# A change to a kernel

A Trainium2 kernel in Tile for eight cores. Each change is traced through the code before it is run; then its result is given, and at the end why.

## The inputs

From the reference program:

~~~python
kernel_name = 'mk_conv_attn_hybrid_d2_conv_nchw768_r2_1fb899'
~~~

The reference program's inputs, by name, type and shape, before any split over the cores:

~~~text
x: bfloat16 [8, 384, 32, 32]
L0_conv_conv_w: bfloat16 [384, 412]
L0_conv_conv_b: bfloat16 [384]
L1_attn_Wq: bfloat16 [384, 384]
L1_attn_Wk: bfloat16 [384, 384]
L1_attn_Wv: bfloat16 [384, 384]
L1_attn_Wo: bfloat16 [384, 384]
L1_attn_bo: bfloat16 [384]
L1_ffn_in_weight: bfloat16 [1536, 384]
L1_ffn_in_bias: bfloat16 [1536]
L1_ffn_out_weight: bfloat16 [1536, 384]
~~~

## The kernel

This version passes the check below.

~~~python
from contextlib import ExitStack
from concourse import mybir
import concourse.bass as bass
from concourse.libnrt import (
    PhysicalAddress,
    get_dma_mask_from_physical,
    logical_to_physical_core_id,
)
BF = mybir.dt.bfloat16
F32 = mybir.dt.float32
ALU = mybir.AluOpType
AF = mybir.ActivationFunctionType
AX = mybir.AxisListType
ET = mybir.EngineType
N = 1024
C = 384
NH = 12
HID = 1536
SCALE = 32 ** (-0.5)
QW = 256
SENDS = [(0, 512), (512, 256), (768, 256)]
def input_shard_spec():
    return {"x": (("core_a", "core_b", "hbm"), None, None, None)}
def _ap(view, offset, dims):
    return bass.AP(view.tensor, view.offset + offset, [list(view.ap[0])] + dims)
def kernel(tc, ins, outs):
    nc = tc.nc
    out = outs[0]
    pid = nc.sync.partition_id()
    x = ins["x"].rearrange("o (j p) h w -> (o p) j (h w)", p=128)
    V, S, G, PE, SP = nc.vector, nc.scalar, nc.gpsimd, nc.tensor, nc.sync
    with (
        tc.sbuf_pool(name="const", bufs=1) as cp,
        tc.sbuf_pool(name="acts", bufs=1) as ap_,
        tc.sbuf_pool(name="work", bufs=2) as wp,
        tc.sbuf_pool(name="pT", bufs=8) as pp,
        tc.psum_pool(name="ring", bufs=3) as rp,
        tc.psum_pool(name="acc", bufs=1) as accp,
        ExitStack() as es,
    ):
        def ring(dt=F32, name="ring"):
            return rp.tile([128, 2, 512 if dt == F32 else 1024], dt, name=name, tag="ring")
        tail = [False]
        def bank(tag, dt=F32):
            if tail[0] and tag == "fb":
                return ring(dt, "tb")[:, 0, :]
            return accp.tile([128, 512 if dt == F32 else 1024], dt, name=tag, tag=tag)
        pro = ExitStack()
        scr = pro.enter_context(tc.sbuf_pool(name="scr", bufs=1))
        S.preload_act_table_set("natural_log_exp_and_others")
        xs = scr.tile([128, 3, N], BF, name="xs")
        SP.dma_start(out=xs[:, 0], in_=x[:, 0])
        S.dma_start(out=xs[:, 1], in_=x[:, 1])
        SP.dma_start(out=xs[:, 2], in_=x[:, 2])
        wc_nat = scr.tile([128, 3, C + 28], BF, name="wc_nat")
        SP.dma_start(out=wc_nat[:], in_=ins["L0_conv_conv_w"].rearrange("(m p) c -> p m c", p=128))
        w_nat = {}
        for nm in ("Wq", "Wk", "Wv"):
            w_nat[nm] = scr.tile([128, 3, C], BF, name=f"{nm}_nat")
            SP.dma_start(out=w_nat[nm][:], in_=ins[f"L1_attn_{nm}"].rearrange("(m p) c -> p m c", p=128))
        bias_nat = cp.tile([18, 128], BF, name="bias_nat")
        SP.dma_start(out=bias_nat[0:3], in_=ins["L0_conv_conv_b"].rearrange("(m p) -> m p", p=128))
        SP.dma_start(out=bias_nat[3:6], in_=ins["L1_attn_bo"].rearrange("(m p) -> m p", p=128))
        SP.dma_start(out=bias_nat[6:18], in_=ins["L1_ffn_in_bias"].rearrange("(m p) -> m p", p=128))
        idf = scr.tile([128, 128], F32, name="idf")
        G.memset(idf[:], 0.0)
        G.affine_select(out=idf[:], in_=idf[:], pattern=[[-1, 128]], compare_op=ALU.not_equal,
                        fill=1.0, base=0, channel_multiplier=1)
        ident = cp.tile([128, 128], BF, name="ident")
        G.tensor_copy(out=ident[:], in_=idf[:])
        gind = scr.tile([128, 3, 32], F32, name="gind")
        G.memset(gind[:], 1.0 / 12)
        for j in range(3):
            G.affine_select(out=gind[:, j], in_=gind[:, j], pattern=[[-12, 32]], compare_op=ALU.is_ge,
                            fill=0.0, base=128 * j, channel_multiplier=1)
            G.affine_select(out=gind[:, j], in_=gind[:, j], pattern=[[12, 32]], compare_op=ALU.is_ge,
                            fill=0.0, base=11 - 128 * j, channel_multiplier=-1)
        gindT = scr.tile([32, C], F32, name="gindT")
        G.memset(gindT[:], 1.0)
        G.affine_select(out=gindT[:], in_=gindT[:], pattern=[[1, C]], compare_op=ALU.is_ge,
                        fill=0.0, base=0, channel_multiplier=-12)
        G.affine_select(out=gindT[:], in_=gindT[:], pattern=[[-1, C]], compare_op=ALU.is_ge,
                        fill=0.0, base=11, channel_multiplier=12)
        mean_w = cp.tile([128, 128], BF, name="mean_w")
        G.memset(mean_w[:], 1.0 / C)
        ones_w = cp.tile([128, 128], BF, name="ones_w")
        G.memset(ones_w[:], 1.0)
        mask = cp.tile([128, 32], BF, name="mask")
        maskf = cp.tile([128, 32], F32, name="maskf")
        G.memset(maskf[:], 0.0)
        for q in range(4):
            G.affine_select(out=maskf[:], in_=maskf[:], pattern=[[-1, 32]], compare_op=ALU.not_equal,
                            fill=1.0, base=-32 * q, channel_multiplier=1)
        G.tensor_copy(out=mask[:], in_=maskf[:])
        fpad = scr.tile([128, 3, 38, 38], BF, name="fpad")
        G.memset(fpad[:, :, 0:3, :], 0.0)
        G.memset(fpad[:, :, 35:38, :], 0.0)
        G.memset(fpad[:, :, 3:35, 0:3], 0.0)
        G.memset(fpad[:, :, 3:35, 35:38], 0.0)
        invf = scr.tile([28, 104 + N + 104], BF, name="invf")
        G.memset(invf[:, 0:104], 0.0)
        G.memset(invf[:, 104 + N:], 0.0)
        def transpose_w_pe(src):
            pt = ring(BF, "ptw")
            for m in range(3):
                for j in range(3):
                    col = (j % 2) * C + m * 128
                    PE.transpose(pt[:, j // 2, col:col + 128], src[:, m, j * 128:(j + 1) * 128], ident[:])
            return pt
        def ptw_a(dst, pt, cpy):
            cpy(out=dst[:, 0:2, :], in_=pt[:, 0, 0:2 * C].rearrange("p (j c) -> p j c", j=2))
        def ptw_b(dst, pt, cpy):
            cpy(out=dst[:, 2, :], in_=pt[:, 1, 0:C])
        def row_sums(w, m, rs):
            junk = wp.tile([128, C], BF, name="junk", tag="junk")
            S.activation(out=junk[:], in_=w[:, m, :], func=AF.Copy, scale=-1.0 / C, accum_out=rs[:, m:m + 1])
        ms = es.enter_context(tc.manual_schedule(engines={ET.PE, ET.Activation, ET.DVE}))
        st = wp.tile([128, 3, 2, 6], F32, name="st")
        mv = wp.tile([128, 3, 2], F32, name="mv")
        for j in (0, 2):
            for hh in range(2):
                V.bn_stats(out=st[:, j, hh, :], in_=xs[:, j, hh * 512:(hh + 1) * 512])
            V.bn_aggr(out=mv[:, j, :], in_=st[:, j].rearrange("p a b -> p (a b)"))
        junkx = scr.tile([128, N], BF, name="junkx")
        junky = scr.tile([128, N], BF, name="junky")
        S.activation(out=junkx[:], in_=xs[:, 1], func=AF.Square, scale=1.0 / 32, accum_out=mv[:, 1, 1:2])
        S.activation(out=junky[:], in_=xs[:, 1], func=AF.Copy, scale=1.0 / 1024, accum_out=mv[:, 1, 0:1])
        sq = wp.tile([128, 2], F32, name="sq")
        m02 = mv[:, 0:3:2, :]
        V.tensor_mul(out=sq[:], in0=m02[:, :, 0], in1=m02[:, :, 0])
        V.tensor_add(out=m02[:, :, 1], in0=m02[:, :, 1], in1=sq[:])
        wcT = scr.tile([128, 3, C], BF, name="wcT")
        ptw = transpose_w_pe(wc_nat)
        pg = bank("fb")
        for j in (1, 0, 2):
            PE.matmul(pg[0:32, 0:2], lhsT=gind[:, j, :], rhs=mv[:, j, :], start=(j == 1), stop=(j == 2))
        rsum = {}
        for nm in ("Wq", "Wk", "Wv"):
            rsum[nm] = cp.tile([128, 3], F32, name=f"rs{nm}")
        def center_w(nm):
            for m in range(3):
                G.tensor_scalar(out=w_nat[nm][:, m, :], in0=w_nat[nm][:, m, :], scalar1=rsum[nm][:, m:m + 1], scalar2=1.0,
                                op0=ALU.add, op1=ALU.mult)
        gs = wp.tile([32, 4], F32, name="gs")
        V.tensor_copy(out=gs[:, 0:2], in_=pg[0:32, 0:2])
        V.tensor_mul(out=gs[:, 2:3], in0=gs[:, 0:1], in1=gs[:, 0:1])
        V.scalar_tensor_tensor(out=gs[:, 2:3], in0=gs[:, 1:2], scalar=1e-5, in1=gs[:, 2:3], op0=ALU.add, op1=ALU.subtract)
        ptw_b(wcT, ptw, V.tensor_copy)
        for m in range(3):
            row_sums(w_nat["Wq"], m, rsum["Wq"])
        S.activation(out=gs[:, 3:4], in_=gs[:, 2:3], func=AF.Ln)
        ab = wp.tile([32, 2], F32, name="ab")
        S.activation(out=ab[:, 0:1], in_=gs[:, 3:4], func=AF.Exp, scale=-0.5)
        V.scalar_tensor_tensor(out=ab[:, 1:2], in0=gs[:, 0:1], scalar=-1.0, in1=ab[:, 0:1], op0=ALU.mult, op1=ALU.mult)
        for m in range(3):
            row_sums(w_nat["Wk"], m, rsum["Wk"])
        ptw_a(wcT, ptw, V.tensor_copy)
        center_w("Wq")
        ptq = transpose_w_pe(w_nat["Wq"])
        wT = {nm: cp.tile([128, 3, C], BF, name=f"{nm}T") for nm in ("Wq", "Wk", "Wv")}
        center_w("Wk")
        pg2 = bank("pvden")
        for j in range(3):
            PE.matmul(pg2[:, 2 * j:2 * j + 2], lhsT=gindT[:, j * 128:(j + 1) * 128], rhs=ab[:], start=True, stop=True)
        abc = wp.tile([128, 3, 2], F32, name="abc")
        V.tensor_copy(out=abc[:], in_=pg2[:, 0:6].rearrange("p (j t) -> p j t", t=2))
        biasT = cp.tile([128, 18], F32, name="biasT")
        pb = bank("fb", BF)
        PE.transpose(pb[:, 0:18], bias_nat[:], ident[0:18, 0:18])
        wccT = scr.tile([28, C], BF, name="wccT")
        pb2 = bank("pvden", BF)
        for m in range(3):
            PE.transpose(pb2[0:28, m * 128:(m + 1) * 128], wc_nat[:, m, C:C + 28], ident[:])
        S.copy(out=biasT[:], in_=pb[:, 0:18])
        S.copy(out=wccT[:], in_=pb2[0:28, 0:C])
        f2 = scr.tile([128, 3, N], BF, name="f2")
        fin = fpad[:, :, 3:35, 3:35]
        for j in range(3):
            V.tensor_scalar(out=fin[:, j], in0=xs[:, j].rearrange("p (r c) -> p r c", c=32), scalar1=abc[:, j, 0:1],
                            scalar2=abc[:, j, 1:2], op0=ALU.mult, op1=ALU.add)
        for j in range(2):
            S.activation(out=f2[:, j], in_=xs[:, j], func=AF.Square, scale=abc[:, j, 0:1], bias=abc[:, j, 1:2])
        for m in range(3):
            junkv = wp.tile([128, C], BF, name="junkv", tag="junkv")
            V.tensor_scalar(out=junkv[:], in0=w_nat["Wv"][:, m, :], scalar1=-1.0 / C, scalar2=None, op0=ALU.mult, op1=ALU.add,
                            accum_out=rsum["Wv"][:, m:m + 1])
        center_w("Wv")
        V.tensor_mul(out=f2[:, 2].rearrange("p (r c) -> p r c", c=32), in0=fin[:, 2], in1=fin[:, 2])
        gsb = scr.tile([128, 8, 266], BF, name="gsb")
        dg = scr.tile([128, 8, 28, 32], BF, name="dg")
        t16 = scr.tile([128, 8, 28, 16], BF, name="t16")
        t8 = scr.tile([128, 8, 28, 8], BF, name="t8")
        t4 = scr.tile([128, 8, 28, 4], BF, name="t4")
        mk = mask[:]
        def gram(bb):
            pgm = ring(F32, "pgm")
            b0 = 2 * bb
            for b2 in range(2):
                for j in range(3):
                    for q in range(4):
                        r = 4 * (b0 + b2) + q
                        PE.matmul(pgm[32 * q:32 * q + 32, b2, 0:266], lhsT=fpad[:, j, 3 + r, 3:35],
                                  rhs=fpad[:, j, r:r + 7, :].rearrange("p a b -> p (a b)"),
                                  start=(j == 0), stop=(j == 2), tile_position=(0, 32 * q))
            S.copy(out=gsb[:, b0:b0 + 2, :], in_=pgm[:, :, 0:266])
        def pick(E, bb):
            b0 = 2 * bb
            gv = gsb[:, b0:b0 + 2]
            for fam, (off, step) in enumerate(((0, 39), (3, 38), (6, 37), (3 * 38, 1))):
                E.tensor_mul(out=dg[:, b0:b0 + 2, fam * 7:(fam + 1) * 7, :],
                             in0=_ap(gv, off, [[266, 2], [step, 7], [1, 32]]),
                             in1=_ap(mk, 0, [[0, 2], [0, 7], [1, 32]]))
        def tree(E, bb):
            b0 = 2 * bb
            E.tensor_add(out=t16[:, b0:b0 + 2], in0=dg[:, b0:b0 + 2, :, 0:16], in1=dg[:, b0:b0 + 2, :, 16:32])
            E.tensor_add(out=t8[:, b0:b0 + 2], in0=t16[:, b0:b0 + 2, :, 0:8], in1=t16[:, b0:b0 + 2, :, 8:16])
            E.tensor_add(out=t4[:, b0:b0 + 2], in0=t8[:, b0:b0 + 2, :, 0:4], in1=t8[:, b0:b0 + 2, :, 4:8])
        gram(0)
        gram(1)
        ptw_a(wT["Wq"], ptq, S.copy)
        ptw_b(wT["Wq"], ptq, S.copy)
        pn = ring(F32, "pn")
        for hh in range(2):
            for j in range(3):
                PE.matmul(pn[0:28, hh, :], lhsT=ones_w[:, 0:28], rhs=f2[:, j, hh * 512:(hh + 1) * 512], start=(j == 0), stop=(j == 2))
        gram(2)
        gram(3)
        lnt = scr.tile([28, N], F32, name="lnt")
        pick(G, 3)
        pick(V, 0)
        tree(V, 0)
        V.tensor_scalar_max(out=lnt[:], in0=pn[0:28].rearrange("p a b -> p (a b)"), scalar1=1e-24)
        pick(V, 1)
        tree(V, 1)
        pick(V, 2)
        tree(V, 2)
        S.activation(out=lnt[:], in_=lnt[:], func=AF.Ln)
        S.activation(out=invf[:, 104:104 + N], in_=lnt[:], func=AF.Exp, scale=-0.5)
        invs = scr.tile([28, N], BF, name="invs")
        iv = invf[0:1, :]
        for fam, (off, step) in enumerate(((-99, 33), (-96, 32), (-93, 31), (-3, 1))):
            SP.dma_start(out=invs[7 * fam:7 * fam + 7, :],
                         in_=bass.AP(iv.tensor, iv.offset + 104 + off, [list(iv.ap[0]), [step, 7], [1, N]]))
        wo_nat = cp.tile([128, 3, C], BF, name="Wo_nat")
        SP.dma_start(out=wo_nat[:], in_=ins["L1_attn_Wo"].rearrange("(m p) c -> p m c", p=128))
        win_nat = cp.tile([128, 12, C], BF, name="win_nat")
        SP.dma_start(out=win_nat[:], in_=ins["L1_ffn_in_weight"].rearrange("(m p) c -> p m c", p=128))
        wout = cp.tile([128, 12, C], BF, name="wout")
        SP.dma_start(out=wout[:], in_=ins["L1_ffn_out_weight"].rearrange("(m p) c -> p m c", p=128))
        t = ap_.tile([128, 3, N], BF, name="t")
        for nm in ("Wk", "Wv"):
            ptq = transpose_w_pe(w_nat[nm])
            ptw_a(wT[nm], ptq, S.copy)
            ptw_b(wT[nm], ptq, S.copy)
        pcA, pcB, pcC = ring(F32, "pcA"), ring(F32, "pcB"), ring(F32, "pcC")
        pcD = bank("fb")
        pcv = {(0, 0): pcA[:, 0, :], (1, 0): pcA[:, 1, :], (0, 1): pcB[:, 0, :], (1, 1): pcB[:, 1, :],
               (2, 0): pcC[:, 0, :], (2, 1): pcD[:]}
        def conv_f(m, hh):
            for j in range(3):
                PE.matmul(pcv[m, hh], lhsT=wcT[:, j, m * 128:(m + 1) * 128],
                          rhs=fpad[:, j, 3 + 16 * hh:19 + 16 * hh, 3:35], start=(j == 0), stop=False)
            if m == 2:
                PE.matmul(pcv[m, hh], lhsT=ident[:], rhs=xs[:, m, hh * 512:(hh + 1) * 512], start=False, stop=False)
        for m, hh in ((0, 0), (1, 0), (2, 0), (0, 1), (1, 1), (2, 1)):
            conv_f(m, hh)
        V.tensor_mul(out=invs[:], in0=invs[:], in1=invf[:, 104:104 + N])
        tree(V, 3)
        corrT = scr.tile([28, N], BF, name="corrT")
        tsq = scr.tile([128, 3, N], BF, name="tsq")
        for hh in range(2):
            pc = bank("pvden")
            hs = slice(hh * 512, (hh + 1) * 512)
            for b in range(4 * hh, 4 * hh + 4):
                for q in range(4):
                    PE.matmul(pc[0:28, (b % 4) * 128:(b % 4 + 1) * 128], lhsT=t4[:, b, :, q], rhs=ident[:],
                              start=(q == 0), stop=(q == 3))
            V.tensor_mul(out=corrT[:, hs], in0=pc[0:28, :], in1=invs[:, hs])
            for m in (2, 0, 1):
                PE.matmul(pcv[m, hh], lhsT=wccT[:, m * 128:(m + 1) * 128], rhs=corrT[:, hs], start=False, stop=True)
            S.activation(out=t[:, 2, hs], in_=pcv[2, hh], func=AF.Identity, bias=biasT[:, 2:3])
            for m in (0, 1):
                V.scalar_tensor_tensor(out=t[:, m, hs], in0=pcv[m, hh], scalar=biasT[:, m:m + 1],
                                       in1=xs[:, m, hs], op0=ALU.add, op1=ALU.add)
            V.tensor_mul(out=tsq[:, 2, hs], in0=t[:, 2, hs], in1=t[:, 2, hs])
            for m in (0, 1):
                S.activation(out=tsq[:, m, hs], in_=t[:, m, hs], func=AF.Square)
        def ln_stats(pm, p2, src, srcsq):
            for j in range(3):
                PE.matmul(pm, lhsT=mean_w[:], rhs=src(j), start=(j == 0), stop=(j == 2))
            for j in range(3):
                PE.matmul(p2, lhsT=mean_w[:], rhs=srcsq(j), start=(j == 0), stop=(j == 2))
        def ln_var(pm, p2, w, mu_sq):
            mu = wp.tile([128, w], F32, name="ln_mu", tag=f"ln_mu{w}")
            mu_sq(mu[:], pm)
            V.scalar_tensor_tensor(out=mu[:], in0=p2, scalar=1e-5, in1=mu[:], op0=ALU.add, op1=ALU.subtract)
            V.tensor_scalar_max(out=mu[:], in0=mu[:], scalar1=1e-5)
            return mu
        def ln_rstd(dst, mu):
            S.activation(out=mu[:], in_=mu[:], func=AF.Ln)
            S.activation(out=dst, in_=mu[:], func=AF.Exp, scale=-0.5)
        def sq_act(o, i):
            S.activation(out=o, in_=i, func=AF.Square)
        def sq_dve(o, i):
            V.tensor_copy(out=o, in_=i)
            G.tensor_mul(out=o, in0=o, in1=o)
        rstd = ap_.tile([128, N], BF, name="rstd")
        qT = ap_.tile([128, 3, N], BF, name="qT")
        kT = ap_.tile([128, 3, N], BF, name="kT")
        vv = ap_.tile([128, 8, C], BF, name="vv")
        rT = wp.tile([128, 8], F32, name="rT")
        def proj_qk(dst, nm, m, hh, ps):
            hs = slice(hh * 512, (hh + 1) * 512)
            for j in range(3):
                PE.matmul(ps, lhsT=wT[nm][:, j, m * 128:(m + 1) * 128], rhs=t[:, j, hs], start=(j == 0), stop=(j == 2))
            V.tensor_mul(out=dst[:, m, hs], in0=ps, in1=rstd[:, hs])
        def mm_v(b, ps):
            for j in range(3):
                PE.matmul(ps, lhsT=t[:, j, b * 128:(b + 1) * 128], rhs=wT["Wv"][:, j, :], start=(j == 0), stop=(j == 2))
        def ev_v(b, ps, E):
            if E is S:
                S.activation(out=vv[:, b, :], in_=ps, func=AF.Copy, scale=rT[:, b:b + 1])
            else:
                V.tensor_scalar(out=vv[:, b, :], in0=ps, scalar1=rT[:, b:b + 1], scalar2=None, op0=ALU.mult)
        def rstd_cols(hh, pr):
            for b in range(4 * hh, 4 * hh + 4):
                PE.matmul(pr[:, b:b + 1], lhsT=rstd[0:1, b * 128:(b + 1) * 128], rhs=ones_w[0:1, 0:1], start=True, stop=True)
            V.tensor_copy(out=rT[:, 4 * hh:4 * hh + 4], in_=pr[:, 4 * hh:4 * hh + 4])
        h0, h1 = slice(0, 512), slice(512, 1024)
        pms = ring(F32, "pms")
        ln_stats(pms[:, 0, :], pms[:, 1, :], lambda j: t[:, j, h0], lambda j: tsq[:, j, h0])
        pm_, p2_ = bank("pvden"), bank("fb")
        ps = ring(F32, "pqk")
        for nm, o in (("Wk", ps[:, 0, :]), ("Wq", ps[:, 1, :])):
            for j in range(3):
                PE.matmul(o, lhsT=wT[nm][:, j, 0:128], rhs=t[:, j, h0], start=(j == 0), stop=(j == 2))
        mu0 = ln_var(pms[:, 0, :], pms[:, 1, :], 512, sq_act)
        ln_stats(pm_[:], p2_[:], lambda j: t[:, j, h1], lambda j: tsq[:, j, h1])
        ln_rstd(rstd[:, h0], mu0)
        V.tensor_mul(out=kT[:, 0, h0], in0=ps[:, 0, :], in1=rstd[:, h0])
        V.tensor_mul(out=qT[:, 0, h0], in0=ps[:, 1, :], in1=rstd[:, h0])
        o_sb = ap_.tile([128, 3, N], BF, name="o_sb")
        t2 = ap_.tile([128, 3, N], BF, name="t2")
        n2 = ap_.tile([128, 3, N], BF, name="n2")
        winT = cp.tile([128, 3, HID], BF, name="winT")
        WoT = cp.tile([128, 3, C], BF, name="WoT")
        def scores(c, g, kp):
            units = []
            for hp in range(2):
                units.append(ring(F32, "s"))
            for k2 in range(2):
                kb = 2 * kp + k2
                for h in range(4):
                    PE.matmul(units[h // 2][:, h % 2, k2 * QW:(k2 + 1) * QW],
                              lhsT=kT[32 * h:32 * h + 32, g, kb * 128:(kb + 1) * 128],
                              rhs=qT[32 * h:32 * h + 32, g, c * QW:(c + 1) * QW], start=True, stop=True,
                              tile_position=(32 * h, 0))
            return units
        def exps(units):
            pts = []
            for u in units:
                pt = pp.tile([128, 2, 2, QW], BF, name="pt", tag="pt")
                S.activation(out=pt[:].rearrange("p h k q -> p h (k q)"), in_=u[:], func=AF.Exp, scale=SCALE)
                pts.append(pt)
            return pts
        def pvden(acc, g, kp, pts):
            for k2 in range(2):
                kb = 2 * kp + k2
                for h in range(4):
                    PE.matmul(acc[32 * h:32 * h + 32, 0:QW], lhsT=vv[:, kb, (4 * g + h) * 32:(4 * g + h + 1) * 32],
                              rhs=pts[h // 2][:, h % 2, k2, :], start=(kb == 0), stop=False, tile_position=(0, 32 * h))
                for h in range(4):
                    PE.matmul(acc[32 * h:32 * h + 32, QW:2 * QW], lhsT=ones_w[:, 0:32],
                              rhs=pts[h // 2][:, h % 2, k2, :], start=False, stop=(kb == 7), tile_position=(0, 32 * h))
        def normalise(acc, c, g, last):
            if last:
                rec = wp.tile([128, QW], F32, name="rec", tag="rec")
                S.activation(out=rec[:], in_=acc[:, QW:2 * QW], func=AF.Ln)
                S.activation(out=rec[:], in_=rec[:], func=AF.Exp, scale=-1.0)
                V.tensor_mul(out=o_sb[:, g, c * QW:(c + 1) * QW], in0=acc[:, 0:QW], in1=rec[:])
                return
            pd = wp.tile([128, 2 * QW], F32, name="pd", tag="pd")
            V.tensor_copy(out=pd[:], in_=acc[:])
            def part(k):
                d = pd[:, QW + k * 128:QW + (k + 1) * 128]
                V.reciprocal(out=d, in_=d)
                G.tensor_mul(out=o_sb[:, g, c * QW + k * 128:c * QW + (k + 1) * 128], in0=pd[:, k * 128:(k + 1) * 128], in1=d)
            later.extend([lambda: part(0), lambda: part(1)])
        def fill_proj():
            items = [(kT, "Wk", 1, 0), 4, 5, (qT, "Wq", 1, 0), 6, 7, (kT, "Wk", 1, 1), (kT, "Wk", 2, 0), (qT, "Wq", 2, 0),
                     (kT, "Wk", 2, 1), (qT, "Wq", 0, 1), (qT, "Wq", 1, 1), (qT, "Wq", 2, 1)]
            for it in items:
                ps = bank("fb")
                if isinstance(it, int):
                    mm_v(it, ps[:, 0:C])
                    ev_v(it, ps[:, 0:C], V)
                else:
                    proj_qk(*it, ps)
                yield
        def fill_transpose(dst, src):
            for half in range(2):
                pt = bank("fb", BF)
                js = (0, 1) if half == 0 else (2,)
                for j in js:
                    for m in range(3):
                        PE.transpose(pt[:, (j % 2) * C + m * 128:(j % 2) * C + (m + 1) * 128],
                                     src[:, m, j * 128:(j + 1) * 128], ident[:])
                V.tensor_copy(out=dst[:, js[0]:js[0] + len(js), :],
                              in_=pt[:, 0:len(js) * C].rearrange("p (j c) -> p j c", j=len(js)))
                yield
        def fill_weights():
            yield from fill_transpose(WoT, wo_nat)
        def fill_win():
            for g4 in range(4):
                yield from fill_transpose(winT[:, :, g4 * C:(g4 + 1) * C], win_nat[:, 3 * g4:3 * g4 + 3, :])
        def where(c):
            for i, (s0, w) in enumerate(SENDS):
                if s0 <= c * QW < s0 + w:
                    return i, slice(c * QW - s0, (c + 1) * QW - s0)
        def fill_pre(c):
            qs = slice(c * QW, (c + 1) * QW)
            ci, cs = where(c)
            while "Wo" not in done or (c and f"pre{c - 1}" not in done):
                yield "blocked"
            for ms in ((0, 1), (2,)):
                po = bank("fb")
                for m in ms:
                    o = po[:, (m % 2) * QW:(m % 2 + 1) * QW]
                    for j in range(3):
                        PE.matmul(o, lhsT=WoT[:, j, m * 128:(m + 1) * 128], rhs=o_sb[:, j, qs], start=(j == 0), stop=(j == 2))
                for m in ms:
                    V.scalar_tensor_tensor(out=t2[:, m, qs], in0=po[:, (m % 2) * QW:(m % 2 + 1) * QW], scalar=biasT[:, 3 + m:4 + m],
                                           in1=t[:, m, qs], op0=ALU.add, op1=ALU.add)
                yield
            tq = wp.tile([128, 3, QW], BF, name="tq", tag="tq")
            V.tensor_mul(out=tq[:], in0=t2[:, :, qs], in1=t2[:, :, qs])
            yield from pause(1)
            pms = bank("fb")
            ln_stats(pms[:, 0:QW], pms[:, QW:2 * QW], lambda j: t2[:, j, qs], lambda j: tq[:, j, :])
            mu = wp.tile([128, QW], F32, name="mu", tag="mu2")
            V.tensor_copy(out=mu[:], in_=pms[:, 0:QW])
            V.tensor_mul(out=mu[:], in0=mu[:], in1=mu[:])
            V.scalar_tensor_tensor(out=mu[:], in0=pms[:, QW:2 * QW], scalar=1e-5, in1=mu[:], op0=ALU.add, op1=ALU.subtract)
            V.tensor_scalar_max(out=mu[:], in0=mu[:], scalar1=1e-5)
            yield
            yield from pause(2)
            r2 = wp.tile([128, QW], BF, name="r2", tag="r2")
            ln_rstd(r2[:], mu)
            V.tensor_mul(out=n2[:, :, qs], in0=t2[:, :, qs], in1=_ap(r2[:], 0, [[0, 3], [1, QW]]))
            yield from pause(1)
            h_ = hid[ci]
            while "win" not in done:
                yield "blocked"
            for k2 in range(6):
                ph = bank("fb")
                for i in range(2):
                    k = 2 * k2 + i
                    for j in range(3):
                        PE.matmul(ph[:, i * QW:(i + 1) * QW], lhsT=winT[:, j, k * 128:(k + 1) * 128], rhs=n2[:, j, qs],
                                  start=(j == 0), stop=(j == 2))
                for i in range(2):
                    k = 2 * k2 + i
                    V.tensor_scalar(out=h_[:, k, cs], in0=ph[:, i * QW:(i + 1) * QW], scalar1=biasT[:, 6 + k:7 + k],
                                    scalar2=None, op0=ALU.add)
                yield
        def fill_out(ci):
            s0, w = SENDS[ci]
            h_ = hid[ci]
            while not {"pre0", "pre1"} <= done:
                yield "blocked"
            for k in (0, 4, 8):
                S.activation(out=h_[:, k:k + 4], in_=h_[:, k:k + 4], func=AF.Gelu)
            for m in range(3):
                py = bank("fb")
                for k in range(12):
                    PE.matmul(py[:, 0:w], lhsT=wout[:, k, m * 128:(m + 1) * 128], rhs=h_[:, k, :], start=(k == 0), stop=(k == 11))
                    if k % 3 == 2 and k < 11:
                        yield True
                V.tensor_add(out=yt[ci][:, m, :], in0=py[:, 0:w], in1=t2[:, m, s0:s0 + w])
                yield
        def phys(arm, r):
            return logical_to_physical_core_id(arm.logical - arm.logical % 8 + r, arm.node_id_4, trn_type="TRN2")
        def send(cc, ci):
            s0, w = SENDS[ci]
            for arm in tc.SwitchCoreId([ET.Pool], n=128):
                r = arm.logical % 8
                dst = phys(arm, 0)
                if r:
                    pa = PhysicalAddress.from_phys(dst)
                    cc.remote_dma(recv[ci][:, r - 1], yt[ci][:], remote_sem=cc.sems[ci], pid=pa.pnc,
                                  routing_id=pa.rid, dma_engine_mask=get_dma_mask_from_physical(phys(arm, r), dst))
                else:
                    tot = sum(bin(get_dma_mask_from_physical(phys(arm, q), dst)).count("1") for q in range(1, 8))
                    cc.wait_entry_barrier(synchronizes=[recv[0][:]])
                    cc.wait_inc(cc.sems[ci], tot, acquire=[recv[ci][:]])
            with tc.If(pid == 0):
                SP.dma_start(out=orr[:, 0, :, s0:s0 + w], in_=yt[ci][:])
                for j in range(3):
                    SP.dma_start(out=orr[:, 1:8, j, s0:s0 + w], in_=recv[ci][:, :, j])
        def pre_tail(c):
            qs = slice(c * QW, (c + 1) * QW)
            ci, cs = where(c)
            po = ring(F32, "po")
            po2 = ring(F32, "po2")
            tq = wp.tile([128, 3, QW], BF, name="tq", tag="tq")
            oo = [(po[:, 0], po[:, 1], po2[:, 0])[m][:, 0:QW] for m in range(3)]
            for m in range(3):
                for j in range(3):
                    PE.matmul(oo[m], lhsT=WoT[:, j, m * 128:(m + 1) * 128], rhs=o_sb[:, j, qs], start=(j == 0), stop=(j == 2))
            for m in range(3):
                V.scalar_tensor_tensor(out=t2[:, m, qs], in0=oo[m], scalar=biasT[:, 3 + m:4 + m], in1=t[:, m, qs],
                                       op0=ALU.add, op1=ALU.add)
                S.activation(out=tq[:, m, :], in_=t2[:, m, qs], func=AF.Square)
            pms = ring(F32, "pmt")
            ln_stats(pms[:, 0, 0:QW], pms[:, 1, 0:QW], lambda j: t2[:, j, qs], lambda j: tq[:, j, :])
            mu = ln_var(pms[:, 0, 0:QW], pms[:, 1, 0:QW], QW, sq_act)
            r2 = wp.tile([128, QW], BF, name="r2", tag="r2")
            ln_rstd(r2[:], mu)
            for j in range(3):
                V.tensor_mul(out=n2[:, j, qs], in0=t2[:, j, qs], in1=r2[:])
            S.activation(out=hid[1][:], in_=hid[1][:], func=AF.Gelu)
            h_ = hid[ci]
            for k4 in range(3):
                ph = ring(F32, "ph")
                for i in range(4):
                    k = 4 * k4 + i
                    o = ph[:, i // 2, (i % 2) * QW:(i % 2 + 1) * QW]
                    for j in range(3):
                        PE.matmul(o, lhsT=winT[:, j, k * 128:(k + 1) * 128], rhs=n2[:, j, qs], start=(j == 0), stop=(j == 2))
                for i in range(4):
                    k = 4 * k4 + i
                    S.activation(out=h_[:, k, cs], in_=ph[:, i // 2, (i % 2) * QW:(i % 2 + 1) * QW], func=AF.Gelu, bias=biasT[:, 6 + k:7 + k])
        def out_tail(ci, banks, share):
            s0, w = SENDS[ci]
            ys = []
            for m in range(3):
                py = banks(m)
                ys.append(py)
                for k in range(12):
                    PE.matmul(py[:, 0:w], lhsT=wout[:, k, m * 128:(m + 1) * 128], rhs=hid[ci][:, k, :], start=(k == 0), stop=(k == 11))
                if m != 0 or not share:
                    for m2 in ((0, 1) if m == 1 and share else (m,)):
                        V.tensor_add(out=yt[ci][:, m2, :], in0=ys[m2][:, 0:w], in1=t2[:, m2, s0:s0 + w])
        steps = [(c, g, kp) for c in range(4) for g in range(3) for kp in range(4)]
        v01 = ring(F32, "v01")
        for b in range(2):
            mm_v(b, v01[:, b, 0:C])
        units = scores(*steps[0])
        mu1 = ln_var(pm_[:], p2_[:], 512, sq_act)
        ln_rstd(rstd[:, h1], mu1)
        pr = bank("fb")
        rstd_cols(0, pr)
        pk1 = bank("pvden")
        for j in range(3):
            PE.matmul(pk1[:], lhsT=wT["Wk"][:, j, 0:128], rhs=t[:, j, h1], start=(j == 0), stop=(j == 2))
        pts = exps(units)
        for b in range(2):
            ev_v(b, v01[:, b, 0:C], V)
        units = scores(*steps[1])
        V.tensor_mul(out=kT[:, 0, h1], in0=pk1[:], in1=rstd[:, h1])
        for b in (2, 3):
            pv2 = bank(("fb", "pvden")[b % 2])
            mm_v(b, pv2[:, 0:C])
            ev_v(b, pv2[:, 0:C], V)
        pr = bank("fb")
        rstd_cols(1, pr)
        pro.close()
        late = es.enter_context(tc.sbuf_pool(name="late", bufs=1))
        recv = [late.tile([128, 7, 3, w], BF, name=f"recv{i}") for i, (_, w) in enumerate(SENDS)]
        yt = [late.tile([128, 3, w], BF, name=f"y{i}") for i, (_, w) in enumerate(SENDS)]
        orr = out.rearrange("b (j p) h w -> p b j (h w)", p=128)
        hid = [late.tile([128, 12, w], BF, name=f"hid{i}") for i, (_, w) in enumerate(SENDS)]
        def center_win(m):
            junkv = wp.tile([128, C], BF, name="junkv", tag="junkv")
            rs = wp.tile([128, 1], F32, name="rs", tag="rs")
            V.tensor_scalar(out=junkv[:], in0=win_nat[:, m, :], scalar1=-1.0 / C, scalar2=None, op0=ALU.mult, op1=ALU.add, accum_out=rs[:])
            G.tensor_scalar(out=win_nat[:, m, :], in0=win_nat[:, m, :], scalar1=rs[:], scalar2=1.0, op0=ALU.add, op1=ALU.mult)
        cur = [0]
        def pause(n):
            t0 = cur[0]
            while cur[0] < t0 + n:
                yield "blocked"
        fillers = [(0, fill_proj(), "proj"), (9, fill_weights(), "Wo")]
        later = []
        holder = []
        done = set()
        with tc.collective(replica_groups=[list(range(8))], shared_outs=[r[:] for r in recv], sems=len(SENDS)) as cc:
            def run_filler(i, n):
                while n > 0:
                    progressed = False
                    for f in list(holder) or [f for f in fillers if f[0] <= i]:
                        r = next(f[1], "end")
                        if r == "blocked":
                            continue
                        progressed = True
                        if r == "end":
                            fillers.remove(f)
                            holder.clear()
                            done.add(f[2])
                            if f[2] == "out0":
                                send(cc, 0)
                        else:
                            n -= 1
                            holder[:] = [f] if r else []
                            if not r:
                                fillers.remove(f)
                                fillers.append(f)
                        break
                    if not progressed:
                        return
            prev = pts
            acc = None
            for i in range(1, len(steps) + 1):
                c, g, kp = steps[i - 1]
                cur[0] = i
                if 4 <= i < 16:
                    center_win(i - 4)
                if i < len(steps):
                    pts = exps(units)
                if i + 1 < len(steps):
                    units = scores(*steps[i + 1])
                n = 2 if i < 4 else (1 if i < 12 else 1.5)
                k = int(n * (i + 1)) - int(n * i)
                if k == 2:
                    run_filler(i, 1)
                if kp == 0:
                    acc = bank("pvden")
                pvden(acc, g, kp, prev)
                if kp == 3:
                    normalise(acc, c, g, i == len(steps))
                    if g == 2 and c < 3:
                        fillers.append((i + 4, fill_pre(c), f"pre{c}"))
                        if c == 0:
                            fillers.append((i, fill_win(), "win"))
                        if c == 1:
                            fillers.append((i, fill_out(0), "out0"))
                prev = pts
                run_filler(i, 1)
                if kp != 3 and later:
                    later.pop(0)()
            while later:
                later.pop(0)()
            while fillers:
                cur[0] += 1
                tail[0] = True
                run_filler(1000, 100)
            pre_tail(3)
            pb_ = {}
            def banks1(m):
                if m == 0:
                    pb_[0] = bank("pvden")
                if m == 2:
                    pb_[2] = bank("fb")
                return (pb_[0][:, 0:QW], pb_[0][:, QW:], pb_[2] if m == 2 else None)[m]
            out_tail(1, banks1, True)
            send(cc, 1)
            out_tail(2, lambda m: ring(F32, "py")[:, 0, :], False)
            send(cc, 2)
~~~

## The check

Each version is built for the chip and then run in the instruction-level simulator with its race detector on. The run must end, and the outputs must be finite and agree with the reference within bounds. A version can fail by a data race, a semaphore race, a deadlock, NaN or inf, wrong values, a read of memory that it has not written, or a refusal by the build. The simulator fills memory that was never written with NaN and refuses most reads of bytes that still belong to an earlier tile. Tile gives a tile its slot at its first write; tiles of one tag take their slots in the order in which the code first writes them, while other ready work may be reordered; a deadlock over slots is found when the kernel is built.

## Change 1, to the kernel above

~~~diff
--- before.py
+++ after.py
@@ -18,6 +18,7 @@
 HID = 1536
 SCALE = 32 ** (-0.5)
 QW = 256
+LIMIT = 60.0
 SENDS = [(0, 512), (512, 256), (768, 256)]
 def input_shard_spec():
     return {"x": (("core_a", "core_b", "hbm"), None, None, None)}
@@ -62,7 +63,7 @@
         SP.dma_start(out=bias_nat[0:3], in_=ins["L0_conv_conv_b"].rearrange("(m p) -> m p", p=128))
         SP.dma_start(out=bias_nat[3:6], in_=ins["L1_attn_bo"].rearrange("(m p) -> m p", p=128))
         SP.dma_start(out=bias_nat[6:18], in_=ins["L1_ffn_in_bias"].rearrange("(m p) -> m p", p=128))
-        idf = scr.tile([128, 128], F32, name="idf")
+        idf = cp.tile([128, 128], F32, name="idf")
         G.memset(idf[:], 0.0)
         G.affine_select(out=idf[:], in_=idf[:], pattern=[[-1, 128]], compare_op=ALU.not_equal,
                         fill=1.0, base=0, channel_multiplier=1)
@@ -81,6 +82,9 @@
                         fill=0.0, base=0, channel_multiplier=-12)
         G.affine_select(out=gindT[:], in_=gindT[:], pattern=[[-1, C]], compare_op=ALU.is_ge,
                         fill=0.0, base=11, channel_multiplier=12)
+        onef = cp.tile([128, 1], F32, name="onef")
+        G.memset(onef[:], 1.0)
+        regs = {}
         mean_w = cp.tile([128, 128], BF, name="mean_w")
         G.memset(mean_w[:], 1.0 / C)
         ones_w = cp.tile([128, 128], BF, name="ones_w")
@@ -92,6 +96,12 @@
             G.affine_select(out=maskf[:], in_=maskf[:], pattern=[[-1, 32]], compare_op=ALU.not_equal,
                             fill=1.0, base=-32 * q, channel_multiplier=1)
         G.tensor_copy(out=mask[:], in_=maskf[:])
+        hself = cp.tile([128, 4], F32, name="hself")
+        G.memset(hself[:], 1.0)
+        G.affine_select(out=hself[:], in_=hself[:], pattern=[[-32, 4]], compare_op=ALU.is_ge, fill=0.0, base=0, channel_multiplier=1)
+        G.affine_select(out=hself[:], in_=hself[:], pattern=[[32, 4]], compare_op=ALU.is_ge, fill=0.0, base=31, channel_multiplier=-1)
+        hsel = cp.tile([128, 4], BF, name="hsel")
+        G.tensor_copy(out=hsel[:], in_=hself[:])
         fpad = scr.tile([128, 3, 38, 38], BF, name="fpad")
         G.memset(fpad[:, :, 0:3, :], 0.0)
         G.memset(fpad[:, :, 35:38, :], 0.0)
@@ -121,10 +131,9 @@
             for hh in range(2):
                 V.bn_stats(out=st[:, j, hh, :], in_=xs[:, j, hh * 512:(hh + 1) * 512])
             V.bn_aggr(out=mv[:, j, :], in_=st[:, j].rearrange("p a b -> p (a b)"))
-        junkx = scr.tile([128, N], BF, name="junkx")
-        junky = scr.tile([128, N], BF, name="junky")
-        S.activation(out=junkx[:], in_=xs[:, 1], func=AF.Square, scale=1.0 / 32, accum_out=mv[:, 1, 1:2])
-        S.activation(out=junky[:], in_=xs[:, 1], func=AF.Copy, scale=1.0 / 1024, accum_out=mv[:, 1, 0:1])
+        f2 = scr.tile([128, 3, N], BF, name="f2")
+        S.activation(out=f2[:, 0], in_=xs[:, 1], func=AF.Square, scale=1.0 / 32, accum_out=mv[:, 1, 1:2])
+        S.activation(out=f2[:, 1], in_=xs[:, 1], func=AF.Copy, scale=1.0 / 1024, accum_out=mv[:, 1, 0:1])
         sq = wp.tile([128, 2], F32, name="sq")
         m02 = mv[:, 0:3:2, :]
         V.tensor_mul(out=sq[:], in0=m02[:, :, 0], in1=m02[:, :, 0])
@@ -173,7 +182,6 @@
             PE.transpose(pb2[0:28, m * 128:(m + 1) * 128], wc_nat[:, m, C:C + 28], ident[:])
         S.copy(out=biasT[:], in_=pb[:, 0:18])
         S.copy(out=wccT[:], in_=pb2[0:28, 0:C])
-        f2 = scr.tile([128, 3, N], BF, name="f2")
         fin = fpad[:, :, 3:35, 3:35]
         for j in range(3):
             V.tensor_scalar(out=fin[:, j], in0=xs[:, j].rearrange("p (r c) -> p r c", c=32), scalar1=abc[:, j, 0:1],
@@ -397,6 +405,77 @@
                 else:
                     proj_qk(*it, ps)
                 yield
+        def fill_flag():
+            sqs = []
+            for w_, src in enumerate((qT, kT)):
+                sqt = hid[0][:, 6 * w_:6 * w_ + 6, :]
+                for g in range(3):
+                    sv = src[:, g].rearrange("p (a b) -> p a b", a=2)
+                    G.tensor_mul(out=sqt[:, 2 * g:2 * g + 2], in0=sv, in1=sv)
+                sqs.append(sqt)
+            yield from pause(6)
+            nq = wp.tile([128, 2, 12], F32, name="nq")
+            for w_ in range(2):
+                pn2 = bank("fb")
+                for b in range(8):
+                    for g in range(3):
+                        PE.matmul(pn2[:, b * 12 + 4 * g:b * 12 + 4 * g + 4], lhsT=sqs[w_][:, 2 * g + b // 4, (b % 4) * 128:(b % 4 + 1) * 128],
+                                  rhs=hsel[:], start=True, stop=True)
+                V.tensor_reduce(out=nq[:, w_, :], in_=pn2[:, 0:96].rearrange("p (b h) -> p h b", h=12), op=ALU.max, axis=AX.X)
+                yield
+            yield from pause(1)
+            pn3 = bank("fb")
+            for w_ in range(2):
+                PE.transpose(pn3[0:12, w_ * 128:(w_ + 1) * 128], nq[:, w_, :], idf[:])
+            nm2 = wp.tile([12, 2], F32, name="nm2")
+            V.tensor_reduce(out=nm2[:], in_=pn3[0:12, 0:256].rearrange("p (w t) -> p w t", w=2), op=ALU.max, axis=AX.X)
+            bad = wp.tile([12, 1], F32, name="bad")
+            V.tensor_mul(out=bad[:], in0=nm2[:, 0:1], in1=nm2[:, 1:2])
+            V.tensor_scalar(out=bad[:], in0=bad[:], scalar1=(LIMIT / SCALE) ** 2, scalar2=None, op0=ALU.is_le)
+            V.tensor_scalar(out=bad[:], in0=bad[:], scalar1=-1.0, scalar2=1.0, op0=ALU.mult, op1=ALU.add)
+            yield from pause(1)
+            pf = bank("fb")
+            PE.matmul(pf[0:1, 0:1], lhsT=bad[:], rhs=onef[0:12, 0:1], start=True, stop=True)
+            flag = ap_.tile([1, 1], mybir.dt.int32, name="flag")
+            V.tensor_copy(out=flag[:], in_=pf[0:1, 0:1])
+            yield from pause(1)
+            regs["bad"] = nc.values_load(flag[0:1, 0:1], engines=[ET.PE, ET.Activation, ET.DVE], min_val=0, max_val=12)
+        def exact_chunk(c):
+            with tc.If(regs["bad"] > 0):
+                for g in range(3):
+                    acc = bank("pvden")
+                    neg = wp.tile([128, QW], BF, name="neg", tag="neg")
+                    for h in range(4):
+                        r = slice(32 * h, 32 * h + 32)
+                        r1 = slice(32 * h, 32 * h + 1)
+                        mx = wp.tile([128, 2, 2], F32, name="mx", tag="mx")
+                        for qt in range(2):
+                            for hh in range(2):
+                                sc = bank("fb")
+                                q0 = c * QW + qt * 128
+                                PE.matmul(sc[:], lhsT=qT[r, g, q0:q0 + 128], rhs=kT[r, g, hh * 512:(hh + 1) * 512],
+                                          start=True, stop=True, tile_position=(32 * h, 0))
+                                V.tensor_reduce(out=mx[:, qt, hh:hh + 1], in_=sc[:], op=ALU.max, axis=AX.X)
+                        mb = wp.tile([128, 2], BF, name="mb", tag="mb")
+                        V.tensor_reduce(out=mb[:], in_=mx[:], op=ALU.max, axis=AX.X)
+                        pt_ = bank("fb", BF)
+                        for qt in range(2):
+                            PE.transpose(pt_[0:1, qt * 128:(qt + 1) * 128], mb[:, qt:qt + 1], ident[:])
+                        V.tensor_scalar(out=neg[r1, :], in0=pt_[0:1, 0:QW], scalar1=-1.0, scalar2=None, op0=ALU.mult)
+                        for kb in range(8):
+                            sc = bank("fb")
+                            PE.matmul(sc[:, 0:QW], lhsT=kT[r, g, kb * 128:(kb + 1) * 128], rhs=qT[r, g, c * QW:(c + 1) * QW],
+                                      start=True, stop=False, tile_position=(32 * h, 0))
+                            PE.matmul(sc[:, 0:QW], lhsT=ones_w[r1, :], rhs=neg[r1, :], start=False, stop=True, tile_position=(32 * h, 0))
+                            pe_ = wp.tile([128, QW], BF, name="pe_", tag="pe_")
+                            S.activation(out=pe_[:], in_=sc[:, 0:QW], func=AF.Exp, scale=SCALE)
+                            PE.matmul(acc[r, 0:QW], lhsT=vv[:, kb, (4 * g + h) * 32:(4 * g + h + 1) * 32], rhs=pe_[:],
+                                      start=(kb == 0), stop=False, tile_position=(0, 32 * h))
+                            PE.matmul(acc[r, QW:2 * QW], lhsT=ones_w[:, 0:32], rhs=pe_[:],
+                                      start=False, stop=(kb == 7), tile_position=(0, 32 * h))
+                    rec = wp.tile([128, QW], F32, name="rec", tag="rec")
+                    V.reciprocal(out=rec[:], in_=acc[:, QW:2 * QW])
+                    V.tensor_mul(out=o_sb[:, g, c * QW:(c + 1) * QW], in0=acc[:, 0:QW], in1=rec[:])
         def fill_transpose(dst, src):
             for half in range(2):
                 pt = bank("fb", BF)
@@ -580,7 +659,7 @@
             t0 = cur[0]
             while cur[0] < t0 + n:
                 yield "blocked"
-        fillers = [(0, fill_proj(), "proj"), (9, fill_weights(), "Wo")]
+        fillers = [(0, fill_proj(), "proj"), (8, fill_flag(), "flag"), (9, fill_weights(), "Wo")]
         later = []
         holder = []
         done = set()
@@ -628,6 +707,16 @@
                 pvden(acc, g, kp, prev)
                 if kp == 3:
                     normalise(acc, c, g, i == len(steps))
+                    if g == 2:
+                        while later:
+                            later.pop(0)()
+                        if c == 0:
+                            while "flag" not in done:
+                                cur[0] += 1
+                                run_filler(i, 1)
+                        while holder:
+                            run_filler(i, 1)
+                        exact_chunk(c)
                     if g == 2 and c < 3:
                         fillers.append((i + 4, fill_pre(c), f"pre{c}"))
                         if c == 0:
~~~

### Trace

1. The hunks in order.
 - `LIMIT = 60.0`: a constant.
 - `idf` moves from pool `scr` to `cp` (512 bytes per partition).
 - `onef` [128,1] F32 is new in `cp`, and the dictionary `regs` is new too.
 - `hself` F32 and `hsel` BF, both [128,4], are built on Pool in `cp`.
 - `junkx`/`junky` go. Their ScalarE outputs land in `f2[:, 0]` and `f2[:, 1]`, and `f2` is created earlier.
 - `fill_flag` is new: `qT`, `kT`, `hid[0]`, PSUM tag `fb`, tiles `nq`, `nm2`, `bad`, `flag`, and a register load on three engines.
 - `exact_chunk(c)` is new: an `If` body with tags `pvden`, `fb`, `neg`, `mx`, `mb`, `pe_`, `rec`, writing `o_sb`.
 - `fillers` gains `(8, fill_flag(), "flag")` between proj and Wo.
 - After each `g == 2, kp == 3`, `later` is drained, the flag filler is forced at c = 0, the holder is drained, and `exact_chunk(c)` is called.

2. Moved `idf`. Its writers stay `G.memset(idf[:], 0.0)` and the `affine_select`, under the same name, and `cp` outlives `pro.close()`. The late transpose in `fill_flag` therefore reads a live identity. Closed by `idf = cp.tile(...)`.

3. `hsel`. The first select keeps p - 32h >= 0 and the second keeps 31 - p + 32h >= 0. Column h is thus 1 exactly on partitions 32h..32h+31. At h = 0 that is 0..31 and at h = 3 it is 96..127. `G.tensor_copy(out=hsel[:], in_=hself[:])` writes it before use. Pool touches only SBUF here, so the operands are legal.

4. `f2` as a dump. ScalarE writes `f2[:, 0]` and `f2[:, 1]` early. The later Square activations for j = 0 and 1 rewrite them in full, and VectorE writes j = 2. The `pn` matmuls read only after those, so the junk values never reach `pn`. The accumulators still go to `mv[:, 1, 1:2]` and `mv[:, 1, 0:1]`. Both shapes are [128, 1024]. Clean.

5. Space. In the prologue `scr` loses 4096 bytes of junk tiles plus the 512 of `idf`. `cp` gains 512 plus small tiles. `wp`, with two slots, gains `neg` 512 and `pe_` 512 each plus small ones, a little over 2 KiB in all. The peak with `scr` open does not grow. With `late` open the growth is about 3 KiB, and `late` (about 72 KiB: recv 43008, yt 6144, hid 24576) is smaller than `scr`, whose `dg`, `fpad`, `t16`, `xs`, `f2`, `tsq` and other tiles come to over 80 KiB. No overflow arises.

6. `fill_flag`, first segment. Before any yield it issues, for each g, `sv = src[:, g]...` and `G.tensor_mul(out=sqt[:, 2 * g:2 * g + 2], in0=sv, in1=sv)`. This reads all 1024 columns of `qT` and `kT` for g = 0, 1, 2. `yield from pause(6)` stands after the reads, so it does not delay them. Question: are all six blocks of each tensor written when this segment is issued?

7. Writers of `qT`. The prologue writes only `qT[:, 0, h0]`. Everything else comes from `proj_qk` in `fill_proj`. The items by index are: 0 kT(1,0), 1 and 2 v blocks, 3 qT(1,0), 4 and 5 v blocks, 6 kT(1,1), 7 kT(2,0), 8 qT(2,0), 9 kT(2,1), 10 qT(0,1), 11 qT(1,1), 12 qT(2,1). The second half of `qT` is written only by items 10, 11 and 12.

8. Pace of the fillers. Each loop trip calls `run_filler(i, 1)` once, and once more if k == 2. For i = 1, n = 2 and k = int(4) - int(2) = 2. For i = 2 and 3, k is also 2. That makes 6 items. For i = 4, n = 1 and k = 5 - 4 = 1, and the same holds through i = 7. That makes 4 more. At entry to trip 8, items 0..9 have been issued and 10..12 have not.

9. Which filler is called first at i = 8? The list starts as [proj, flag, Wo]. After proj's first bare yield, r is None, so `fillers.remove(f)` and `fillers.append(f)` give [flag, Wo, proj]. Later trips with i < 8 see only proj eligible and leave that order. At i = 8 the filter `f[0] <= i` admits flag (8) and proj (0), in the order flag, proj. `holder` is empty because proj yields None. So `next(f[1], "end")` runs the flag generator first.

10. Following it: the flag generator issues the three Pool multiplies with `src = qT`, reading columns 512:1024 of all three blocks, and then returns "blocked". The loop continues to proj, which issues item 10 after the read. Items 11 and 12 follow at i = 9 and later. Could reordering by Tile save the read? A later write to bytes read earlier in the code is a write-after-read dependency: the writer waits for the reader. The order is therefore fixed as read first on every schedule.

11. Are those bytes written under any other name? `qT` is an `ap_` tile in a bufs=1 pool with its own slot. `scores` only reads it, and the column blocks for c = 2 are first needed near step 24, which is why the unchanged code is unaffected. `kT` is complete: (0,0) and (0,1) come from the prologue, and (1,0), (1,1), (2,0), (2,1) are items 0, 6, 7 and 9. The read of `qT[:, g, 512:1024]` is thus of memory never written, which the simulator holds as NaN.

12. If the read were let through, the NaN squares would enter `hid[0]` and then the norm matmuls and the max reduction. The comparison `is_le` against (LIMIT / SCALE) ** 2 might turn a NaN into 0 and select the exact path, so outputs could even be finite. The bad read comes well before that.

13. Remaining flag code. `pn2[:, 0:96]` is fully written by 8 x 3 x 4 columns. `nq` [128, 12] F32 transposed with F32 `idf` gives [12, 128]. The matmul with `bad` [12, 1] and `onef[0:12]` gives a count from 0 to 12, matching `max_val=12`. The forced loop at c = 0 raises `cur[0]`, so the pauses expire.

14. `exact_chunk`. `neg[r1, :]` is written on partition 32h and read there by the K = 1 matmul with `ones_w[r1, :]`. `sc` opens with `start=True`, and the second matmul adds. `acc[r, 0:QW]` starts at kb = 0 and clears only its own quadrant's bits, so the denominator columns first overwrite and then accumulate. The PSUM bf16 transposes have even width 128. The body uses PE, ScalarE and VectorE, the three engines that loaded the register. No earlier fault appears here.

15. Weighing. The certain fault is the Pool multiply issued at trip 8 over the half of `qT` that items 10..12 write later. It holds on every schedule and is met before the flag, the `If` or any send. It is forecast as a read of unwritten memory, with reported NaN on the way as the nearest alternative name.

Verdict before the run: it reads memory that it has not written, or goes out of bounds (chance of passing: 4 in 100).

### Result

The version read memory that it had not written, or went out of bounds.

~~~text
concourse.bass_interp.WorkerFailure: Worker process crashed during simulation: 1 (exit code 1), 2 (exit code 1), 3 (exit code 1), 4 (exit code 1), 5 (exit code 1), 6 (exit code 1), 7 (exit code 1), 8 (exit code 1)
Worker 1 raised RuntimeError: Attempt to read data for sbuf tensor qT_563 (id: 64) accessed memory that's partially uninitialized
(The other workers' errors are in this exception's `raised`, and on stderr.)
~~~

## Trying a fix

Steps 6 to 11 found this fault. The message names `qT_563` as partially uninitialized on worker 1, and lists workers 1 to 8 as crashed. `fill_flag` squares all of `qT` at trip 8, before items 10 to 12 write columns 512 to 1023. A repair can hold those reads until `proj` ends; a gate in `fill_flag` does so whatever the rotation.

~~~diff
--- before.py
+++ after.py
@@ -407,4 +407,6 @@
                 yield
         def fill_flag():
+            while "proj" not in done:
+                yield "blocked"
             sqs = []
             for w_, src in enumerate((qT, kT)):
~~~

`done` gains `proj` only when its generator ends, so every block of `qT` and `kT` is written earlier in the code than the squares. The forced loop at trip 12 still admits `proj` and raises `cur[0]`, so the gate and the pauses expire without an endless loop. No tile is added, so space is unchanged. The remaining risk is the register load and the `If` bodies, which the first fault hid; their operands and slots appear sound. Chance of passing: 77 in 100.

The patched version passed the check.

The pass confirms that holding the squares until `proj` ends cures the read; the patched version was not run on a chip. The printed message gives the tensor for worker 1 only; for workers 2 to 8 it gives just the crash. The gate holds more than the fault needs: the `kT` squares could be issued at trip 8, but now all squares are issued in the forced loop of trip 12, with no attention step before the norm matmuls. Gating only the `qT` squares, with `kT` first, would order less. The pass does not show that the exact path was taken.

## Why change 1 failed

Tile orders accesses as the code issues them and keeps an earlier read ahead of a later write, so a read issued before its producer has none. Before the change only `scores` read `qT`, each block after the code that writes it: the first half of block 1 comes from item 3 at trip 2 and is read at trip 3, and columns 512 to 1023 are first read by the scores of step 24. `yield from pause(6)` gave no protection, as it stands after the reads. A chip would square leftover SBUF bytes, and the overflow guard would be decided partly on them; whether an output would change was not run.

The trace in hindsight. The forecast was right, and by the real cause. Steps 7 to 10 decided it, and step 11 holds too. One remark in step 10 is loose: trip 9 goes to Wo, which then stands ahead of proj for trip 11 as well, so item 11 comes at i = 10 and item 12 at i = 12. Both are still after the read, so the forecast does not change. The first result settles the read, and the pass of the patched version bears out step 13 as far as the check reaches. Of step 14 it shows only that the body builds, since nothing printed shows that the `If` was entered. The NaN path of step 12 was not run.

To carry over. When a cooperative filler that reads a whole tensor is added beside the one that writes it in pieces, count the pieces issued before its first trip, follow the list rotation, and check that any pause or gate stands before the reads and lasts until the last piece they need has been issued.
